# A change to a kernel

A Trainium2 kernel in raw Bass. Each change is traced through the code before it is run; then its result is given, and at the end why.

## The inputs

The reference program's inputs, by name, type and shape:

~~~text
L0_attn_x: float32 [8, 1024, 256]
L0_attn_Wq: float32 [256, 256]
L0_attn_bq: float32 [256]
L0_attn_Wk: float32 [256, 256]
L0_attn_bk: float32 [256]
L0_attn_Wv: float32 [256, 256]
L0_attn_bv: float32 [256]
L0_attn_Wp: float32 [256, 256]
L0_attn_bp: float32 [256]
L0_attn_rel_bias_table: float32 [32, 16]
L0_ffn_col_emb: float32 [16, 256]
L0_ffn_gate_w1: float32 [256, 128]
L0_ffn_gate_b1: float32 [128]
L0_ffn_gate_w2: float32 [128, 16]
L0_ffn_gate_b2: float32 [16]
L0_ffn_W_cols: float32 [16, 256, 64]
L0_ffn_b_cols: float32 [16, 64]
L0_ffn_proj_w: float32 [1024, 256]
L0_ffn_proj_b: float32 [256]
L0_ffn_ln_g: float32 [256]
L0_ffn_ln_b: float32 [256]
~~~

## The kernel

This version passes the check below. Parts that the changes do not touch are left out, as marked.

~~~python
from contextlib import ExitStack
import numpy as np
import concourse.bass as bass
from concourse import mybir
from concourse.alu_op_type import AluOpType as ALU
F32 = mybir.dt.float32
BF16 = mybir.dt.bfloat16
ACT = mybir.ActivationFunctionType
AX = mybir.AxisListType
P = 128
B, T, C = 8, 1024, 256
H, D = 16, 16
GH = 4
NG = H // GH
NT = T // P
CT = 2
CH = CT * P
NC = T // CH
KC = C // P
# ... lines 20 to 28 left out
LEAD = NG + 1
HALF = 512
EXTRA = E
QKV = 3 * C + EXTRA
STEPS = [
# ... lines 34 to 38 left out
SLOTS = NS * GH
BIASED = [0, 1, 2, 6, 7, 8, 9]
# ... lines 41 to 47 stand in the diff
    ([(2, 0, 128, 0), (3, 0, 256, 256)], [("far", 2, 0, 128, 1, 1), ("far", 3, 256, 256, 1, 1)]),
    ([(4, 384, 640, 0), (5, 512, 768, 256)], [("near", 4, 0), ("near", 5, 256)]),
# ... lines 50 to 54 left out
ALL_ROWS = [(h, k) for ks in (EARLY, LATE) for h in range(GH) for k in ks]
FIRST_LATE = (0, LATE[0])
MIDDLE, LAST = (3, 5, 6), (4, 7, 8, 9)
FIRST_ROWS = [(h, k) for ks in (EARLY, MIDDLE, LAST) for h in range(GH) for k in ks]
# ... lines 59 to 69 left out
BESIDE = {1: [('columns', 3)],
# ... lines 71 to 81 left out
          15: [('qk_begun', 1)],
          16: [('qk', 1)],
# ... lines 84 to 95 stand in the diff
          35: [('project_begun', 1)],
# ... lines 97 to 123 stand in the diff
    for at, (stage, arg) in enumerate(plan):
        if first <= at < last:
            dve = 8 if (stage, arg) == ("columns", C_PIECES - 1) else DVE_TIME.get(stage, 0)
# ... lines 127 to 129 left out
    for at, p in enumerate(plan):
# ... lines 131 to 141 left out
NEEDS = {"qk_begun": "x_turn", "qk": "x_turn", "v": "x_turn", "hidden": "x_turn",
         "project_begun": "y_turn", "project": "y_turn",
         "y_turn": "o_turn", "y2_stats": "columns"}
class Order:
    def __init__(self):
# ... lines 147 to 154 stand in the diff
            needs = self.used["hidden"]
        if stage == "pv":
            needs = self.used["score", arg]
        self.stages.append((stage, g, arg, self.banks, self.rings, needs))
        ringed = stage in ("score", "neurons", "hidden")
        self.used[stage] = self.rings if ringed else self.banks
# ... lines 161 to 195 left out
        for stage, arg in plan:
# ... lines 197 to 203 left out
def prologue():
# ... lines 205 to 209 left out
        for stage in BETWEEN:
# ... lines 211 to 215 left out
    def spread(stages, rows):
        done = 0
        for at, (stage, g, arg) in enumerate(stages):
            o.add(stage, g, arg)
            upto = len(rows) * (at + 1) // len(stages)
            for row in rows[done:upto]:
                o.add("row", -1, row)
            done = upto
    def each(g, text):
        return [(stage, g, int(arg[0]) if arg else None) for stage, *arg in map(str.split, text.split(", "))]
    for stage in FIRST:
# ... lines 227 to 230 left out
    between(-4, {"next v 1": [("load_q", -2, None), ("load_k", -2, None)]})
    between(-3, {"next v 1": [("load_part", -2, 2)]})
    early, last = GH * len(EARLY), GH * len(LAST)
# ... lines 234 to 245 stand in the diff
def layer_kernel(nc, a, out):
    ctx = ExitStack()
    with ctx:
        def sb(name, shape, dt=F32):
            return ctx.enter_context(nc.sbuf_tensor(name, shape, dt))
        def pb(name, shape, dt=F32):
            return ctx.enter_context(nc.psum_tensor(name, shape, dt))
        def sem(name):
            return ctx.enter_context(nc.semaphore(name))
        kept_d = nc.dram_tensor("kept_d", (B, NC, P, 2, CT * C), F32, kind="Internal").ap()
        parts_d = nc.dram_tensor("parts_d", (B, 3, 2 * KC, P, T), BF16, kind="Internal").ap()
# ... lines 257 to 262 stand in the diff
        w_qkv = sb("w_qkv", [P, KC, QKV])
        w_out = sb("w_out", [P, KC, C])
        w_hid = sb("w_hid", [P, KC, P])
# ... lines 266 to 272 stand in the diff
        b_proj = sb("b_proj", [P, C])
        gain = sb("gain", [P, C])
# ... lines 275 to 281 stand in the diff
        x = sb("x", [P, 2, CT, C])
        stats = sb("stats", [P, CT, 6])
# ... lines 284 to 291 left out
        ffn_t = again[:, 1, :].rearrange("p (k n) -> p k n", n=CH)
# ... lines 293 to 302 stand in the diff
        gate_in = sb("gate_in", [P, CT, E])
# ... lines 304 to 325 left out
        maxima = sb("maxima", [P, 3, GH * NT])
        shift = sb("shift", [P, GH * NT])
        shift_l = sb("shift_l", [P, 2, GH * NT])
# ... lines 329 to 334 stand in the diff
        y_t = sb("y_t", [P, KC, CH])
# ... lines 336 to 339 left out
        bank_pair = [pb(f"bank{i}", [P, 512]) for i in range(2)]
        setup_in = sem("setup_in")
        qk_weights_in = sem("qk_weights_in")
# ... lines 343 to 345 left out
        turn_step = sem("turn_step")
        quarter_in = sem("quarter_in")
        columns_in = sem("columns_in")
        filled = sem("filled")
        embedded = sem("embedded")
        rest_bias = sem("rest_bias")
        cast = sem("cast")
# ... lines 353 to 357 left out
        bank_filled = [sem(f"bank_filled{i}") for i in range(2)]
        bank_drained = [sem(f"bank_drained{i}") for i in range(2)]
# ... lines 360 to 371 left out
        kept_out = sem("kept_out")
# ... lines 373 to 383 stand in the diff
        rest_out = sem("rest_out")
# ... lines 385 to 414 left out
        def bank_use(bank_n, use):
            return (use + bank_n[1]) % 2, bank_n[0] + (use + bank_n[1]) // 2
# ... lines 417 to 433 left out
        def loaded_group(b, g):
            tb, tg = (0, g + 2) if g < 0 else (b, g + 2) if g + 2 < NG else (b + 1, g + 2 - NG)
            return tb, tg, tb * NG + tg
        def wait(eng, s, value):
            if not isinstance(value, int) or value > 0:
# ... lines 439 to 460 stand in the diff
            def every(ap1d, n):
                return bass.AP(ap1d.tensor, 0, [[0, P], [1, n]])
            x_v = a["x"].rearrange("b (c t p) f -> b c p t f", c=NC, p=P)
            out_v = out.rearrange("b (c t p) f -> b c p t f", c=NC, p=P)
            def load_x(fb, c):
                wait(sp, xn_ready, fb * NC + c - 1)
# ... lines 467 to 479 stand in the diff
                (rank[:, :], every(a["rank"], E)),
                (b_proj[:, :], every(a["proj_b"], C)), (gain[:, :], every(a["ln_g"], C)),
# ... lines 482 to 484 left out
            late_weights += [
                (w_out[:, :, :], a["Wp"].rearrange("(k p) n -> p k n", p=P)),
                (w_proj[:, :, :], a["proj_w"].rearrange("(m p) n -> p m n", p=P)),
# ... lines 488 to 501 stand in the diff
            sp.wait_ge(offsets_out, 16)
            for r in (1, 0):
                sp.dma_start(sheared_d[r], bass.AP(offsets_d.tensor, r * (H * N_OFF + P),
                                                   [[N_OFF, H], [0, SHEARED], [1, SHEAR]])).then_inc(sheared, 16)
            def load_late(first, last):
                with nc.allow_non_contiguous_dma(reason="one bias per partition, once"):
                    for dst, src in late_weights[first:last]:
                        sp.dma_start(dst, src).then_inc(columns_in, 16)
            def load_near(r, near, first, last, landed):
                for p in range(0, P, SHEARED):
                    sp.dma_start(near[p:p + SHEARED, first:last, :],
# ... lines 513 to 523 stand in the diff
                    fb, c, n = chunk_of(b, g)
                    i, use = bank_use(bank_n, banks)
                    bank = bank_pair[i]
                    tile_n = ring_n[0] + rings
                    ab, ag, gi = next_group(b, g)
                    if stage == "load_q":
                        tb, tg, ti = loaded_group(b, g)
                        for i in range(3):
                            sp.wait_ge(parts_out[i], tb * (NC * 16) + NC // 2 * 16)
# ... lines 533 to 543 left out
                    elif stage == "load":
                        tb, tg, ti = loaded_group(b, g)
# ... lines 546 to 553 left out
                    elif stage == "load_part":
# ... lines 555 to 557 left out
                        alone(sp)
# ... lines 559 to 565 stand in the diff
                            load_near(1, near_rows, GH, H, near_in)
                            load_near(0, near_cols, GH, H, near_in)
                    elif stage == "load_v":
                        tb, tg, ti = loaded_group(b, g)
                        sp.wait_ge(v_out, (tb + 1) * (NC * 16))
                        alone(sp)
                        wait(sp, v_aug_ready, ti)
# ... lines 573 to 589 left out
                    elif stage == "middle" and arg == 1:
                        for i, ready in enumerate((hi_ready, mid_ready, lo_ready)):
                            sp.wait_ge(ready, n * CT + CT)
# ... lines 593 to 598 stand in the diff
                        mb, mc, m = ffn_of(b, g, 2)
                        sp.wait_ge(kept_out, m * 16)
                        alone(sp)
                        wait(sp, moments2_ready, m)
# ... lines 603 to 642 left out
            sp.wait_ge(v_out, B * NC * 16)
            sp.wait_ge(rest_out, B * NC * 16)
            sp.wait_ge(kept_out, (B * NC - 1) * 16)
        @block.gpsimd
        def _(pool):
            fills = [(y2[BUCKETS:BUCKETS + 1, 0, 0:H], LOWEST), (power[:, :], -0.5), (maxima[:, :, :], LOWEST)]
            fills += [(stack_k[i][STACK:STACK + 3], 1.0) for i in range(2)]
            assert len(fills) == FILLS
# ... lines 651 to 656 stand in the diff
            pool.tensor_tensor(norm[0:E, 2, 0:1], norm[0:E, 1, 0:1], power[0:E, 0:1], ALU.pow) \
                .then_inc(embedded, 1)
            pool.wait_ge(embedded, 4)
            def body(stages, b, bank_n, ring_n):
                for stage, g, arg, banks, rings, needs in stages:
                    fb, c, n = chunk_of(b, g)
                    i, use = bank_use(bank_n, banks)
                    bank = bank_pair[i]
# ... lines 665 to 701 left out
                    elif stage == "skip":
# ... lines 703 to 709 left out
                        wait(pool, kept_in, m * 16)
                        for t in range(CT):
# ... lines 712 to 730 stand in the diff
                        for t in range(CT):
                            ins = pool.tensor_tensor(rest[:, t, :], rest[:, t, :], b_rest[:, :], ALU.add)
                        ins.then_inc(rest_ready, 1)
                    elif stage == "middle":
# ... lines 735 to 742 stand in the diff
                        pool.wait_ge(v_in_done, gi * 16 + 16)
                        wait(pool, probs_used, (gi - 1) * NS + PROBS)
# ... lines 745 to 760 left out
        def _(act):
            act.sem_inc(bank_drained[0], 1)
            act.sem_inc(bank_drained[1], 1)
            act.sem_inc(ring_drained, RING)
            act.sem_inc(o_out, 1)
            act.dma_start(qk[0:BUCKETS + 1, :, :], a["offset_picks"]).then_inc(setup_in, 16)
# ... lines 767 to 772 stand in the diff
                act.wait_ge(bank_filled[r], 1)
                act.activation(y[0:H, 2 * r:2 * r + 2, :].rearrange("h a c -> h (a c)"), bank_pair[r][0:H, :],
# ... lines 775 to 781 stand in the diff
            act.activation(pick[:, :], act_t[0:E, 1:5, :].rearrange("p m n -> p (m n)"), ACT.Copy) \
                .then_inc(cast, 1)
            act.wait_ge(cast, 3)
            act.sem_inc(bank_drained[0], 1)
            act.sem_inc(bank_drained[1], 1)
            def body(stages, b, bank_n, ring_n):
                for stage, g, arg, banks, rings, needs in stages:
                    fb, c, n = chunk_of(b, g)
                    i, use = bank_use(bank_n, banks)
                    bank = bank_pair[i]
# ... lines 792 to 819 left out
                    elif stage == "hidden":
# ... lines 821 to 823 left out
                        act.activation(hid_t[:, :], ring[(rings + ring_n[1]) % RING][:, 0:CH], ACT.Gelu,
                                       bias=b_hid[:, 0:1]).then_inc(ring_drained, 1)
                    elif stage == "gate":
                        act.wait_ge(bank_drained[i], use + 2)
                        act.activation(gate_th[:, :, :], gate_in[:, :, :], ACT.Tanh, scale=0.5) \
                            .then_inc(tanh_ready, 1)
# ... lines 830 to 849 stand in the diff
                    elif stage == "shift_turn":
                        act.wait_ge(bank_filled[i], use + 1)
                        wait(act, shift_in, gi * 48)
                        act.activation(shift_t[:, :], bank[:, :].bitcast(BF16)[0:3 * GH * NT, 0:P], ACT.Copy) \
                            .then_inc(bank_drained[i], 1)
# ... lines 855 to 863 left out
                    elif stage == "y_turn":
# ... lines 865 to 869 left out
                        ins.then_inc(bank_drained[i], 1)
            run(act, body)
        @block.tensor
        def _(pe):
            pe.wait_ge(setup_in, SETUP_LOADS * 16)
            pe.wait_ge(filled, 1)
            for r in range(2):
# ... lines 877 to 883 stand in the diff
                                   ident[0:E, 0:E])
            ins.then_inc(bank_filled[0], 1)
            pe.wait_ge(cast, 3)
            pe.nop().then_inc(bank_filled[1], 1)
            pe.sem_inc(probs_used, PROBS)
            def body(stages, b, bank_n, ring_n):
                for stage, g, arg, banks, rings, needs in stages:
                    fb, c, n = chunk_of(b, g)
                    i, use = bank_use(bank_n, banks)
                    bank = bank_pair[i]
# ... lines 894 to 948 left out
                    elif stage == "x_turn":
                        pe.wait_ge(xn_ready, n + 1)
                        for t in range(CT):
                            for k in range(KC):
                                ins = pe.transpose(bank[:, (t * KC + k) * P:(t * KC + k + 1) * P],
# ... lines 954 to 968 stand in the diff
                        pe.wait_ge(ring_drained, tile_n + 1)
                        for k in range(KC):
# ... lines 971 to 973 left out
                    elif stage == "gate":
                        pe.wait_ge(ring_drained, ring_n[0] + (needs + (1 + RING)))
# ... lines 976 to 989 stand in the diff
                        for t in range(CT):
                            ins = pe.transpose(bank[0:E, t * P:(t + 1) * P], others[:, t, :], ident[:, :])
                        ins.then_inc(bank_filled[i], 1)
                    elif stage == "shift_turn":
                        pe.wait_ge(shift_step, gi * 6 + 6)
                        pe.transpose(bank[:, :].bitcast(BF16)[0:3 * GH * NT, 0:P],
                                     shift_p[:, :, :].rearrange("p r j -> p (r j)"), ident_b[:, :]) \
                            .then_inc(bank_filled[i], 1)
# ... lines 998 to 1035 left out
                    elif stage in ("project_begun", "project"):
# ... lines 1037 to 1040 left out
                        if stage == "project":
                            ins.then_inc(bank_filled[i], 1)
            run(pe, body)
        @block.vector
        def _(dve):
            dve.sem_inc(rows_drained, 2)
            dve.sem_inc(inv_ready, 1)
# ... lines 1048 to 1063 stand in the diff
            def body(stages, b, bank_n, ring_n):
                for stage, g, arg, banks, rings, needs in stages:
                    fb, c, n = chunk_of(b, g)
                    i, use = bank_use(bank_n, banks)
                    bank = bank_pair[i]
# ... lines 1069 to 1151 left out
                    elif stage == "center":
                        dve.wait_ge(rstd_ready, n + 1)
                        wait(dve, kept_out, (n - 1) * 16)
                        for t in range(CT):
# ... lines 1156 to 1188 stand in the diff
                                          ALU.mult, ALU.add).then_inc(bank_drained[i], 1)
                    elif stage == "gate":
                        dve.wait_ge(bank_filled[i], use + 1)
                        dve.tensor_tensor(gate_in[:, :, :], bank[:, 0:CT * E].rearrange("p (t e) -> p t e", e=E),
                                          b_gate[:, :].rearrange("p (o e) -> p o e", o=1)
                                          .to_broadcast((P, CT, E)), ALU.add).then_inc(bank_drained[i], 1)
# ... lines 1195 to 1219 left out
                    elif stage == "mask_turn":
                        dve.wait_ge(share_ready, n + 1)
                        dve.tensor_reduce(total[:, :], shares[:, :, :], AX.X, ALU.add).then_inc(chosen, 1)
# ... lines 1223 to 1235 stand in the diff
                        dve.wait_ge(weight_ready, m + 1)
# ... lines 1237 to 1241 left out
                        ins.then_inc(bank_drained[i], 1)
                    elif stage == "y2_stats":
                        i, use = bank_use(bank_n, needs)
# ... lines 1245 to 1261 left out
                    elif stage == "project":
                        dve.wait_ge(bank_filled[i], use + 1)
                        dve.wait_ge(rest_in_done[arg % 2], projected(b, g) * (NC // 2 * 16) + (arg // 2 + 1) * 16)
                        sum_ = result[:, arg % 2].rearrange("p t n -> p (t n)")
# ... lines 1266 to 1273 stand in the diff
FILLS = 5
# ... lines 1275 to 1287 left out
    cos, sin = np.cos(angle).astype(f), np.sin(angle).astype(f)
    rotary = np.stack([cos, sin, -sin], axis=1).reshape(NT, P, 3, D // 2).transpose(1, 0, 2, 3)
# ... lines 1290 to 1312 left out
    arrays, args = {}, {}
# ... lines 1314 to 1316 left out
        args[name] = nc.dram_tensor(f"in_{name}_dram", arr.shape, mybir.dt.from_np(arr.dtype),
                                    kind="ExternalInput").ap()
# ... lines 1319 to 1322 left out
~~~

## The check

Each version is built for the chip and then run in the instruction-level simulator with its race detector on. The run must end, and the outputs must be finite and agree with the reference within bounds. A version can fail by a data race, a semaphore race, a deadlock, NaN or inf, wrong values, a read of memory that it has not written, or a refusal by the build. The simulator fills memory that was never written with NaN and refuses most reads of bytes that still belong to an earlier tile.

## Change 1, to the kernel above

~~~diff
--- before.py
+++ after.py
@@ -41,7 +41,7 @@
 LAST_STEP = (2, NS - 1)
 RING = 3
 PROBS = 4
-SETUP = 2
+SETUP = 4
 ROW_TILES = [
     ([(0, 0, 128, 0), (1, 0, 256, 256)], [("near", 0, 0), ("near", 1, 256)]),
     ([(2, 128, 384, 0), (3, 256, 512, 256)], [("near", 2, 0), ("near", 3, 256)]),
@@ -84,12 +84,12 @@
           17: [('hidden', None)],
           19: [('v', 1)],
           21: [('gate', None), ('o_turn', 0)],
-          23: [('qk_turn', 0)],
+          23: [('cast', 0)],
           25: [('left', 0), ('middle', 0)],
           26: [('y_turn', 0)],
           28: [('load_k', None), ('project_begun', 0)],
           29: [('project', 0)],
-          30: [('qk_turn', 1)],
+          30: [('cast', 1)],
           31: [('left', 1)],
           32: [('y_turn', 1)],
           34: [('middle', 1)],
@@ -97,27 +97,27 @@
           37: [('project', 1)]}
 OPENING = [("columns", 0), ("columns", 1), ("columns", 2)]
 NEURONS = [("neurons", (k, m)) for k in range(EM // N_PIECES) for m in range(N_PIECES)]
-FIRST = ["stats", "center", "x_turn", "qk_begun 0", "qk 0", "turn 0", "qk_begun 1", "qk 1", "turn 1", "v 0", "v 1",
+FIRST = ["stats", "center", "x_turn", "qk_begun 0", "qk 0", "qk_begun 1", "qk 1", "turn 1", "v 0", "v 1",
          "hidden", "gate"]
-BETWEEN = ["next center", "choose", "next x_turn", "qk_turn 0", "left 0", "middle 0", "later stats", "tie",
-           "next qk_begun 0", "next qk 0", "qk_turn 1", "left 1", "next turn 0", "choice", "middle 1",
+BETWEEN = ["next center", "choose", "next x_turn", "cast 0", "left 0", "middle 0", "later stats", "tie",
+           "next qk_begun 0", "next qk 0", "cast 1", "left 1", "choice", "middle 1",
            "next qk_begun 1", "next qk 1", "next turn 1", "mask_turn", "next v 0", "next v 1", "next hidden",
            "next gate"]
 CLOSING = [("load", None), ("load_v", None), ("neurons", (0, 0)), ("neurons", (0, 1)), ("pv", NS - 1), ("o_out", 1),
            ("neurons", (1, 0)), ("neurons", (1, 1)), ("neurons", (2, 0)), ("shift", None),
            ("stats", None), ("choose", None), ("neurons", (2, 1)), ("neurons", (3, 0)), ("finish", None),
            ("neurons", (3, 1)), ("tie", None), ("o_turn", 1), ("shift_turn", None), ("center", None)]
-FRONT = {"x_turn", "qk_begun", "qk", "v", "hidden", "gate", "choose", "tie", "qk_turn", "left", "middle"}
+FRONT = {"x_turn", "qk_begun", "qk", "v", "hidden", "gate", "choose", "tie", "cast", "left", "middle"}
 FRONT_AHEAD = {"stats", "center"}
 FRONT_BEHIND = {"choice", "mask_turn"}
 FFN = {"ffn_in", "skip", "neurons"}
 FFN_LATER = {"columns", "y2_stats", "finish", "rest_in"}
-BANKED = {"x_turn", "qk", "v", "gate", "qk_turn", "mask_turn", "o_turn", "shift_turn",
+BANKED = {"x_turn", "qk", "v", "gate", "mask_turn", "o_turn", "shift_turn",
           "columns", "y_turn", "project"}
 PE_TIME = {"score": 2, "pv": 9, "columns": 9, "neurons": 10, "x_turn": 4, "qk": 9, "v": 9, "qk_begun": 9,
-           "project_begun": 9, "hidden": 9, "qk_turn": 4, "mask_turn": 2, "o_turn": 4, "y_turn": 4,
+           "project_begun": 9, "hidden": 9, "mask_turn": 2, "o_turn": 4, "y_turn": 4,
            "project": 9}
-DVE_TIME = {"score": 2, "center": 7, "qk": 6, "v": 5, "gate": 1, "choose": 3, "tie": 4, "choice": 3,
+DVE_TIME = {"score": 2, "center": 7, "v": 5, "gate": 1, "choose": 3, "tie": 4, "choice": 3,
             "y2_stats": 10, "mask_turn": 3, "left": 6, "o_turn": 6, "project": 6, "finish": 7, "stats": 10}
 def with_rows(plan, first, last, rows):
     spare, most = [], 0
@@ -147,8 +147,6 @@
         self.stages, self.banks, self.rings, self.used = [], 0, 0, {}
     def add(self, stage, g, arg=None):
         needs = self.used.get(NEEDS.get(stage))
-        if stage in ("left", "middle"):
-            needs = self.used["qk_turn", arg]
         if stage == "turn":
             needs = self.used["qk", arg]
         if stage == "gate":
@@ -234,12 +232,12 @@
     rows = FIRST_ROWS[:early], FIRST_ROWS[early:-last], FIRST_ROWS[-last:]
     neurons = [[(stage, g, arg) for stage, arg in NEURONS] for g in (-2, -1)]
     columns = [("columns", -1, k) for k in range(C_PIECES)]
-    spread(each(-2, "qk_turn 0, left 0, middle 0, qk_turn 1, left 1, middle 1") + [("load_part", -2, 3)], [])
+    spread(each(-2, "cast 0, left 0, middle 0, cast 1, left 1, middle 1") + [("load_part", -2, 3)], [])
     spread(neurons[0] + each(-1, "center"), rows[0])
     spread(each(-2, "choose, load_v") + each(-1, "x_turn, qk_begun 0, qk 0") + each(-2, "tie")
            + each(-1, "qk_begun 1, qk 1") + each(-2, "choice") + each(-1, "v 0, v 1, load_q, load_k, rest_in")
            + each(-2, "mask_turn") + each(-1, "hidden, gate"), rows[1])
-    spread(columns + each(-1, "choose, qk_turn 0, left 0, middle 0, y2_stats, ffn_in, qk_turn 1, left 1, middle 1, tie, "
+    spread(columns + each(-1, "choose, cast 0, left 0, middle 0, y2_stats, ffn_in, cast 1, left 1, middle 1, tie, "
                           "load, skip, widen, load_v") + [("stats", 0, None)] + neurons[1][:4], rows[2])
     spread([("shift", -1, None)] + neurons[1][4:] + each(-1, "finish, shift_turn") + [("center", 0, None)], [])
     return o
@@ -257,6 +255,7 @@
         v_d = nc.dram_tensor("v_d", (B, P, NT, C), F32, kind="Internal").ap()
         rest_d = nc.dram_tensor("rest_d", (B, P, NT, C), F32, kind="Internal").ap()
         offsets_d = nc.dram_tensor("offsets_d", (2, H, N_OFF), F32, kind="Internal").ap()
+        turns_d = nc.dram_tensor("turns_d", (NC, P, 2, CH), F32, kind="Internal").ap()
         sheared_d = nc.dram_tensor("sheared_d", (2, H, SHEARED, SHEAR), F32, kind="Internal").ap()
         ident = sb("ident", [P, P])
         ident_b = sb("ident_b", [P, P], BF16)
@@ -266,7 +265,8 @@
         w_gate = sb("w_gate", [P, E])
         w_cols = sb("w_cols", [P, KC, E * N])
         w_proj = sb("w_proj", [P, EM, C])
-        b_qkv = sb("b_qkv", [P, 3 * C])
+        b_qk = sb("b_qk", [P, 2 * KC])
+        b_v = sb("b_v", [P, C])
         b_gate = sb("b_gate", [P, E])
         b_hid = sb("b_hid", [P, 1])
         b_cols = sb("b_cols", [P, EM])
@@ -275,7 +275,7 @@
         b_rest = sb("b_rest", [P, C])
         rank = sb("rank", [P, E])
         power = sb("power", [P, CT])
-        rotary = sb("rotary", [P, NT, 3, D // 2])
+        turns = sb("turns", [P, 2, 2, CH])
         pick = sb("pick", [E, EM * P], BF16)
         near_rows = sb("near_rows", [P, H, 2 * P])
         near_cols = sb("near_cols", [P, H, 2 * P])
@@ -293,10 +293,9 @@
         def normed(g):
             return (skip, ffn_t) if g == -LEAD else (xn, xn_t)
         rest = sb("rest", [P, CT, C])
-        qk = sb("qk", [P, CT, 2 * C])
-        rot = sb("rot", [P, CT, 2 * C])
+        qk = sb("qk", [P, 2, KC, CH])
+        rot = sb("rot", [P, 2, KC, CH])
         parts = [sb(f"part{i}", [P, 2 * KC, CH], BF16) for i in range(3)]
-        left = sb("left", [P, 2 * KC, P])
         v = sb("v", [P, CT, C])
         like = sb("like", [P, CT, E])
         hid_t = sb("hid_t", [P, CH])
@@ -329,6 +328,10 @@
         shift_p = sb("shift_p", [P, 3, GH * NT], BF16)
         shift_t = sb("shift_t", [3 * GH * NT, P], BF16)
         probs = sb("probs", [P, PROBS, GH, HALF])
+        rotary = probs[:, 0, 0, 0:NT * 3 * (D // 2)].rearrange("p (t k e) -> p t k e", k=3, e=D // 2)
+        w_raw = probs[:, 1, 0:2, :].rearrange("p r (k n) -> p r k n", n=C)
+        tables = probs[:, 2, :, :]
+        angles = probs[:, 3, :, :].rearrange("p a n -> p (a n)")
         o_sb = sb("o_sb", [P, HALF])
         inv = sb("inv", [P, 4, GH])
         y = sb("y", [P, NT, C])
@@ -373,11 +376,16 @@
         kept_in = sem("kept_in")
         x_again = sem("x_again")
         rest_ready = sem("rest_ready")
+        sorted_ready = [sem(f"sorted_ready{i}") for i in range(2)]
+        angles_ready = sem("angles_ready")
+        turns_out = sem("turns_out")
+        turns_in = [sem(f"turns_in{i}") for i in range(2)]
         rope_step = sem("rope_step")
         rot_ready = sem("rot_ready")
         v_ready = sem("v_ready")
         hi_ready = sem("hi_ready")
         mid_ready = sem("mid_ready")
+        left_ready = sem("left_ready")
         lo_ready = sem("lo_ready")
         parts_out = [sem(f"parts_out{i}") for i in range(3)]
         v_out = sem("v_out")
@@ -439,22 +447,24 @@
                 eng.wait_ge(s, value)
         def alone(eng):
             eng.sem_inc(counted, 1)
-        def turned(c, t, k, n):
-            return rotary[:, c * CT + t, k, :].rearrange("p (g h e) -> p g h e", g=1, h=1) \
-                .to_broadcast((P, n, GH, D // 2))
-        def swaps(t, c, lanes):
-            n = (lanes.stop - lanes.start) // (GH * D)
-            q5 = qk[:, t, lanes].rearrange("p (g h s e) -> p g h s e", h=GH, s=2, e=D // 2)
-            r5 = rot[:, t, lanes].rearrange("p (g s e h) -> p g h s e", h=GH, s=2, e=D // 2)
-            return [(ALU.mult, (r5[:, :, :, s, :], q5[:, :, :, 1 - s, :], turned(c, t, 2 - s, n))) for s in range(2)]
-        def by_cos(t, c, lanes):
-            n = (lanes.stop - lanes.start) // D
-            q4 = qk[:, t, lanes].rearrange("p (h s e) -> p h s e", s=2, e=D // 2)
-            return q4, q4, rotary[:, c * CT + t, 0, :].rearrange("p (h s e) -> p h s e", h=1, s=1) \
-                .to_broadcast((P, n, 2, D // 2))
-        def added(t, lanes):
-            r4 = rot[:, t, lanes].rearrange("p (g d h) -> p g h d", h=GH, d=D)
-            return r4, qk[:, t, lanes].rearrange("p (g h d) -> p g h d", h=GH, d=D), r4
+        def ropes(n, r):
+            return n if n < NC else NC + 2 * (n - NC) + r
+        def rotated(eng, n, r):
+            if r == 1 and n < NC:
+                eng.wait_ge(turn_step, n * 3 + 3)
+            else:
+                eng.wait_ge(rot_ready, ropes(n, r) + 1)
+        def by_sin(n, r):
+            return [(rot[:, r, s, :], qk[:, r, 1 - s, :], turns[:, n % 2, 1, :], ALU.mult) for s in range(KC)]
+        def by_cos(n, r):
+            cos = turns[:, n % 2, 0, :].rearrange("p (o t) -> p o t", o=1).to_broadcast((P, KC, CH))
+            return qk[:, r], qk[:, r], cos, ALU.mult
+        def added(r):
+            return [(rot[:, r, s, :], qk[:, r, s, :], rot[:, r, s, :], op) for s, op in enumerate((ALU.subtract, ALU.add))]
+        def sort_weights(eng, r):
+            for k in range(KC):
+                eng.tensor_copy(w_qkv[:, k, r * C:(r + 1) * C].rearrange("p (s e h) -> p s e h", s=2, h=H),
+                                w_raw[:, r, k, :].rearrange("p (h s e) -> p s e h", s=2, h=H)).then_inc(sorted_ready[r], 1)
         block = ctx.enter_context(nc.Block())
         @block.sync
         def _(sp):
@@ -467,13 +477,14 @@
                 alone(sp)
                 sp.dma_start(x[:, c % 2], x_v[fb, c]).then_inc(x_in[c % 2], 16)
             qk_weights = [
-                (w_qkv[:, :, 0:C], a["Wq"].rearrange("(k p) n -> p k n", p=P)),
-                (w_qkv[:, :, C:2 * C], a["Wk"].rearrange("(k p) n -> p k n", p=P)),
-                (b_qkv[:, 0:C], every(a["bq"], C)), (b_qkv[:, C:2 * C], every(a["bk"], C)),
-                (rotary[:, :, :, :], a["rotary"])]
+                (w_raw[:, 0, :, :], a["Wq"].rearrange("(k p) n -> p k n", p=P)),
+                (w_raw[:, 1, :, :], a["Wk"].rearrange("(k p) n -> p k n", p=P))]
+            qk_weights += [(b_qk[:, r * KC + s:r * KC + s + 1],
+                            bass.AP(a[name].tensor, s * (D // 2), [[1, D // 2], [D, H], [1, 1]]))
+                           for r, name in enumerate(("bq", "bk")) for s in range(KC)]
             first_weights = [
                 (w_qkv[:, :, 2 * C:3 * C], a["Wv"].rearrange("(k p) n -> p k n", p=P)),
-                (b_qkv[:, 2 * C:3 * C], every(a["bv"], C)),
+                (b_v[:, :], every(a["bv"], C)),
                 (w_hid[:, :, :], a["gate_w1"].rearrange("(k p) n -> p k n", p=P)),
                 (b_hid[:, :], a["gate_b1"].rearrange("(p o) -> p o", o=1)),
                 (w_gate[:, :], a["gate_w2"]), (b_gate[:, :], every(a["gate_b2"], E)),
@@ -488,14 +499,23 @@
                 (b_cols[:, :], bass.AP(a["b_cols"].tensor, 0, [[1, P], [P, EM]]))]
             assert (len(qk_weights), len(first_weights), len(late_weights)) == (QK_LOADS, LOADS, LATE_LOADS)
             load_x(0, 0)
-            for dst, src in qk_weights:
-                sp.dma_start(dst, src).then_inc(qk_weights_in, 16)
+            with nc.allow_non_contiguous_dma(reason="one bias per partition, once"):
+                for dst, src in qk_weights:
+                    sp.dma_start(dst, src).then_inc(qk_weights_in, 16)
             load_x(0, 1)
             with nc.allow_non_contiguous_dma(reason="one bias per partition, once"):
                 for dst, src in first_weights:
                     sp.dma_start(dst, src).then_inc(weights_in, 16)
             sp.sem_inc(result_out[0], 16)
             sp.sem_inc(result_out[1], 16)
+            def load_turns(n):
+                sp.dma_start(turns[:, n % 2], turns_d[n % NC]).then_inc(turns_in[n % 2], 16)
+            for i in range(2):
+                sp.wait_ge(bank_drained[i], 4)
+            sp.dma_start(turns_d.rearrange("c p k n -> p c (k n)"), tables).then_inc(turns_out, 16)
+            sp.wait_ge(turns_out, 16)
+            load_turns(0)
+            load_turns(1)
             sp.wait_ge(offsets_made, 2)
             sp.dma_start(offsets_d.rearrange("r h n -> h r n"),
                          y[0:H, 0:4, :].rearrange("h (r a) c -> h r (a c)", r=2)).then_inc(offsets_out, 16)
@@ -513,11 +533,13 @@
                                  bass.AP(sheared_d.tensor, (r * H + first) * SHEARED * SHEAR + P - r - p,
                                          [[SHEAR - 1, SHEARED], [SHEARED * SHEAR, last - first], [1, 2 * P]])) \
                         .then_inc(landed, 16)
+            def part_of(tb, i, at, tg, times):
+                return bass.AP(parts_d.tensor, (((tb * 3 + i) * 2 * KC + at) * P + tg * GH) * T + times.start,
+                               [[H * T, D], [T, GH], [1, times.stop - times.start]])
             def load_half(tb, tg, part, of, at, stack, landed):
-                lanes = slice((tg % 2) * GH * D, (tg % 2 + 1) * GH * D)
                 times = slice(part * HALF, (part + 1) * HALF)
                 for r in range(2 * 3):
-                    src = parts_d[tb, of[r], at + tg // 2, lanes, times].rearrange("(d h) t -> d h t", d=D)
+                    src = part_of(tb, of[r], at, tg, times)
                     sp.dma_start(stack[tg % 2][r * D:(r + 1) * D, :, times], src).then_inc(landed[tg % 2], 16)
             def body(stages, b, bank_n, ring_n):
                 for stage, g, arg, banks, rings, needs in stages:
@@ -559,7 +581,7 @@
                         times = slice(arg * CH, (arg + 1) * CH)
                         for of, at, stack in ((Q_PARTS, 0, stack_q), (K_PARTS, KC, stack_k)):
                             for r in range(2 * 3):
-                                src = parts_d[0, of[r], at, 0:GH * D, times].rearrange("(d h) t -> d h t", d=D)
+                                src = part_of(0, of[r], at, 0, times)
                                 sp.dma_start(stack[0][r * D:(r + 1) * D, :, times], src).then_inc(landed, 16)
                         if arg == NC - 1:
                             load_near(0, near_cols, 0, GH, near_in)
@@ -593,6 +615,8 @@
                             alone(sp)
                             sp.dma_start(parts_d[fb, i, :, :, c * CH:(c + 1) * CH].rearrange("q p t -> p q t"),
                                          parts[i][:, :, :]).then_inc(parts_out[i], 16)
+                        if n + 2 < B * NC:
+                            load_turns(n + 2)
                         if g < -2:
                             load_late(g + LEAD, g + LEAD + 1 if g < -3 else LATE_LOADS)
                     elif stage == "ffn_in":
@@ -651,6 +675,10 @@
             for k, (dst, value) in enumerate(fills):
                 wait(pool, filled, k)
                 pool.memset(dst, value).then_inc(filled, 1)
+            pool.wait_ge(filled, FILLS)
+            pool.wait_ge(qk_weights_in, QK_LOADS * 16)
+            sort_weights(pool, 0)
+            pool.wait_ge(sorted_ready[0], KC)
             pool.wait_ge(embedded, 1)
             pool.tensor_scalar(norm[0:E, 1, 0:1], norm[0:E, 0, 0:1], 1e-24, None, ALU.max).then_inc(embedded, 1)
             pool.wait_ge(embedded, 2)
@@ -712,19 +740,21 @@
                             ins = pool.tensor_tensor(skip[:, t, :], skip[:, t, :], b_proj[:, :], ALU.add)
                         ins.then_inc(skip_ready, 1)
                     elif stage == "qk":
-                        t = arg
+                        if arg == 1 and n < NC:
+                            continue
+                        k = ropes(n, arg)
                         pool.wait_ge(bank_drained[i], use + 2)
-                        if g == -LEAD and t == 0:
-                            pool.wait_ge(qk_weights_in, QK_LOADS * 16)
-                        wait(pool, hi_ready, n * CT + (t + 1 - CT))
-                        lanes = slice(0, C if g < -1 else 2 * C)
-                        for op, args in swaps(t, c, lanes):
-                            ins = pool.tensor_tensor(*args, op)
+                        pool.wait_ge(turns_in[n % 2], (n // 2 + 1) * 16)
+                        wait(pool, left_ready, n * KC + (arg + 1 - KC))
+                        for operands in by_sin(n, arg):
+                            ins = pool.tensor_tensor(*operands)
                         ins.then_inc(rope_step, 1)
-                        pool.wait_ge(rope_step, n * (2 * CT) + (2 * t + 1))
-                        pool.tensor_tensor(*by_cos(t, c, lanes), ALU.mult).then_inc(rope_step, 1)
-                        pool.wait_ge(rope_step, n * (2 * CT) + (2 * t + 2))
-                        pool.tensor_tensor(*added(t, lanes), ALU.add).then_inc(rot_ready, 1)
+                        pool.wait_ge(rope_step, 2 * k + 1)
+                        pool.tensor_tensor(*by_cos(n, arg)).then_inc(rope_step, 1)
+                        pool.wait_ge(rope_step, 2 * k + 2)
+                        for operands in added(arg):
+                            ins = pool.tensor_tensor(*operands)
+                        ins.then_inc(rot_ready, 1)
                     elif stage == "rest_in":
                         mb, mc, m = ffn_of(b, g, 1)
                         pool.wait_ge(x_again, (m + 1) * 16)
@@ -735,8 +765,8 @@
                         t = arg
                         pool.wait_ge(mid_ready, n * CT + (t + 1))
                         wait(pool, parts_out[2], n * 16)
-                        pool.tensor_tensor(parts[2][:, :, t * P:(t + 1) * P], left[:, :, :],
-                                           parts[1][:, :, t * P:(t + 1) * P], ALU.subtract).then_inc(lo_ready, 1)
+                        pool.tensor_tensor(parts[2][:, KC * t:KC * t + KC, :], qk[:, t],
+                                           parts[1][:, KC * t:KC * t + KC, :], ALU.subtract).then_inc(lo_ready, 1)
                     elif stage == "widen":
                         if g == -1:
                             pool.wait_ge(padded, PADS)
@@ -767,6 +797,7 @@
             act.dma_start(y2[0:BUCKETS, 0, 0:H], a["rel_bias_table"]).then_inc(setup_in, 16)
             act.dma_start(act_t[0:E, 0, :], a["col_emb"]).then_inc(setup_in, 16)
             act.dma_start(ident[:, :], a["ident"]).then_inc(setup_in, 16)
+            act.dma_start(rotary, a["rotary"]).then_inc(setup_in, 16)
             act.dma_start(act_t[0:E, 1:5, :].rearrange("p m n -> p (m n)"), a["pick"]).then_inc(setup_in, 16)
             act.wait_ge(setup_in, SETUP_LOADS * 16)
             for r in range(2):
@@ -775,7 +806,10 @@
                                ACT.Copy).then_inc(offsets_made, 1)
                 act.wait_ge(offsets_made, r + 1)
                 act.sem_inc(bank_drained[r], 1)
-            act.wait_ge(bank_filled[0], 2)
+            for j in range(NC):
+                act.wait_ge(bank_filled[j % 2], 2 + j // 2)
+                act.activation(tables[:, j, :], bank_pair[j % 2][:, :], ACT.Copy).then_inc(bank_drained[j % 2], 1)
+            act.wait_ge(bank_filled[0], SETUP)
             act.activation(w_qkv[:, :, 3 * C:QKV], bank_pair[0][:, 0:KC * E].rearrange("p (k e) -> p k e", e=E),
                            ACT.Copy).then_inc(cast, 1)
             act.activation(ident_b[:, :], ident[:, :], ACT.Copy).then_inc(cast, 1)
@@ -830,20 +864,24 @@
                     elif stage == "choice":
                         act.wait_ge(chosen, n * CHOSEN_STEPS + 4)
                         act.activation(shares[:, :, :], below[:, :, :], ACT.Exp).then_inc(share_ready, 1)
-                    elif stage == "qk_turn":
-                        t = arg
+                    elif stage == "qk":
                         act.wait_ge(bank_filled[i], use + 1)
+                        if g == -LEAD:
+                            act.wait_ge(qk_weights_in, QK_LOADS * 16)
+                        wait(act, lo_ready, n * KC + (arg + 1 - KC))
+                        for s in range(KC):
+                            ins = act.activation(qk[:, arg, s, :], bank[:, s * CH:(s + 1) * CH], ACT.Identity,
+                                                 bias=b_qk[:, arg * KC + s:arg * KC + s + 1])
+                        ins.then_inc(bank_drained[i], 1)
+                    elif stage == "cast":
+                        rotated(act, n, arg)
                         wait(act, parts_out[0], n * 16)
-                        act.activation(parts[0][:, :, t * P:(t + 1) * P],
-                                       bank[:, :].rearrange("p (q n) -> p q n", n=P), ACT.Copy) \
-                            .then_inc(hi_ready, 1)
+                        act.activation(parts[0][:, KC * arg:KC * arg + KC, :], rot[:, arg], ACT.Copy).then_inc(hi_ready, 1)
                     elif stage == "middle":
                         t = arg
-                        j, turned = bank_use(bank_n, needs)
-                        act.wait_ge(bank_drained[j], turned + 2)
+                        act.wait_ge(left_ready, n * KC + (t + 1))
                         wait(act, parts_out[1], n * 16)
-                        act.activation(parts[1][:, :, t * P:(t + 1) * P], left[:, :, :], ACT.Copy) \
-                            .then_inc(mid_ready, 1)
+                        act.activation(parts[1][:, KC * t:KC * t + KC, :], qk[:, t], ACT.Copy).then_inc(mid_ready, 1)
                     elif stage == "mask_turn":
                         act.wait_ge(bank_filled[i], use + 1)
                         act.activation(others_t[:, c, :], bank[0:E, 0:CH], ACT.Copy).then_inc(bank_drained[i], 1)
@@ -877,7 +915,16 @@
                 pe.wait_ge(bank_drained[r], 1)
                 pe.matmul(bank_pair[r][0:H, :], y2[0:BUCKETS + 1, 0, 0:H], qk[0:BUCKETS + 1, r, :],
                           start=True, stop=True).then_inc(bank_filled[r], 1)
-            pe.wait_ge(bank_drained[0], 2)
+            pe.wait_ge(angles_ready, 1)
+            for j in range(NC):
+                pe.wait_ge(bank_drained[j % 2], 2 + j // 2)
+                for k in range(2):
+                    for t in range(CT):
+                        at = (j * CT + t) * 2 + k
+                        ins = pe.transpose(bank_pair[j % 2][:, (k * CT + t) * P:(k * CT + t + 1) * P],
+                                           angles[:, at * P:(at + 1) * P], ident[:, :])
+                ins.then_inc(bank_filled[j % 2], 1)
+            pe.wait_ge(bank_drained[0], SETUP)
             pe.wait_ge(embedded, 4)
             for k in range(KC):
                 ins = pe.transpose(bank_pair[0][:, k * E:(k + 1) * E], y2n[0:E, 1, k * P:(k + 1) * P],
@@ -954,15 +1001,21 @@
                                                    normed(g)[0][:, t, k * P:(k + 1) * P], ident[:, :])
                         ins.then_inc(bank_filled[i], 1)
                     elif stage in ("qk_begun", "qk", "v"):
-                        cols = slice(2 * C, QKV) if stage == "v" else slice(0, 2 * C)
-                        if g == -LEAD and stage != "qk":
-                            pe.wait_ge(qk_weights_in, QK_LOADS * 16)
+                        if g == -LEAD and stage == "qk_begun":
+                            pe.wait_ge(sorted_ready[0], KC)
+                            pe.wait_ge(sorted_ready[1], KC)
                         if g == -LEAD and stage == "v":
                             pe.wait_ge(weights_in, LOADS * 16)
-                        for k in {"qk_begun": (0,), "qk": (1,), "v": (0, 1)}[stage]:
-                            ins = pe.matmul(bank[:, 0:cols.stop - cols.start],
-                                            normed(g)[1][:, k, arg * P:(arg + 1) * P], w_qkv[:, k, cols],
-                                            start=(k == 0), stop=(k == KC - 1))
+                        if stage == "v":
+                            for k in range(KC):
+                                ins = pe.matmul(bank[:, 0:QKV - 2 * C], normed(g)[1][:, k, arg * P:(arg + 1) * P],
+                                                w_qkv[:, k, 2 * C:QKV], start=(k == 0), stop=(k == KC - 1))
+                        else:
+                            half = 0 if stage == "qk_begun" else 1
+                            cols = (arg * KC + half) * P
+                            for k in range(KC):
+                                ins = pe.matmul(bank[:, half * CH:(half + 1) * CH], w_qkv[:, k, cols:cols + P],
+                                                normed(g)[1][:, k, :], start=(k == 0), stop=(k == KC - 1))
                         if stage != "qk_begun":
                             ins.then_inc(bank_filled[i], 1)
                     elif stage == "hidden":
@@ -976,14 +1029,6 @@
                         for t in range(CT):
                             ins = pe.matmul(bank[:, t * E:(t + 1) * E], hid_t[:, t * P:(t + 1) * P],
                                             w_gate[:, :], start=True, stop=True)
-                        ins.then_inc(bank_filled[i], 1)
-                    elif stage == "qk_turn":
-                        pe.wait_ge(rot_ready, n * CT + (arg + 1))
-                        if g < -1:
-                            pe.wait_ge(turn_step, (n * CT + arg + 1) * 3)
-                        for q in range(2 * KC):
-                            ins = pe.transpose(bank[:, q * P:(q + 1) * P], rot[:, arg, q * P:(q + 1) * P],
-                                               ident[:, :])
                         ins.then_inc(bank_filled[i], 1)
                     elif stage == "mask_turn":
                         pe.wait_ge(chosen, n * CHOSEN_STEPS + 7)
@@ -1048,16 +1093,21 @@
             for i in range(2):
                 dve.memset(v_aug[i][:, :, :, :], 0.0).then_inc(padded, 1)
             dve.wait_ge(setup_in, SETUP_LOADS * 16)
+            dve.tensor_copy(angles.rearrange("p (t k h) -> p t k h", t=NT, h=H),
+                            rotary[:, :, 0:2, :].rearrange("p t k (e o) -> p t (k e) o", o=1)
+                            .to_broadcast((P, NT, D, H))).then_inc(angles_ready, 1)
             emb = act_t[0:E, 0, :]
             dve.tensor_tensor_reduce(y2n[0:E, 0, :], emb, emb, 1.0, 0.0, ALU.mult, ALU.add,
                                      norm[0:E, 0, 0:1]).then_inc(embedded, 1)
             dve.wait_ge(padded, 2)
             for i in range(2):
                 dve.memset(v_aug[i][:, :, :, D:D + 1], 1.0).then_inc(padded, 1)
+            dve.wait_ge(qk_weights_in, QK_LOADS * 16)
+            sort_weights(dve, 1)
             dve.wait_ge(embedded, 3)
             dve.tensor_scalar(y2n[0:E, 1, :], emb, norm[0:E, 2, 0:1], None, ALU.mult).then_inc(embedded, 1)
             dve.wait_ge(filled, FILLS)
-            dve.wait_ge(bank_filled[0], 2)
+            dve.wait_ge(bank_filled[0], SETUP)
             dve.wait_ge(bank_filled[1], 1)
             def each(col):
                 return col.rearrange("p (t o) -> p t o", o=1).to_broadcast((P, CT, E))
@@ -1156,33 +1206,26 @@
                             ins = dve.tensor_scalar(normed(g)[0][:, t, :], x[:, c % 2, t, :], moments[:, t, 0:1],
                                                     rstd[:, t:t + 1], ALU.subtract, ALU.mult)
                         ins.then_inc(xn_ready, 1)
-                    elif stage == "qk":
-                        dve.wait_ge(bank_filled[i], use + 1)
-                        if g == -LEAD and arg == 0:
-                            dve.wait_ge(qk_weights_in, QK_LOADS * 16)
-                        wait(dve, rot_ready, n * CT + (arg + 1 - CT))
-                        if -LEAD < g < 0:
-                            dve.wait_ge(turn_step, ((n - 1) * CT + arg + 1) * 3)
-                        dve.tensor_tensor(qk[:, arg, :], bank[:, :], b_qkv[:, 0:2 * C], ALU.add) \
-                            .then_inc(bank_drained[i], 1)
                     elif stage == "turn":
                         i, use = bank_use(bank_n, needs)
-                        at = (n * CT + arg) * 3
                         dve.wait_ge(bank_drained[i], use + 2)
-                        wait(dve, hi_ready, n * CT + (arg + 1 - CT))
-                        for op, args in swaps(arg, c, slice(C, 2 * C)):
-                            ins = dve.tensor_tensor(*args, op)
+                        dve.wait_ge(turns_in[n % 2], (n // 2 + 1) * 16)
+                        wait(dve, left_ready, n * KC)
+                        for operands in by_sin(n, 1):
+                            ins = dve.tensor_tensor(*operands)
                         ins.then_inc(turn_step, 1)
-                        dve.wait_ge(turn_step, at + 1)
-                        dve.tensor_tensor(*by_cos(arg, c, slice(C, 2 * C)), ALU.mult).then_inc(turn_step, 1)
-                        dve.wait_ge(turn_step, at + 2)
-                        dve.tensor_tensor(*added(arg, slice(C, 2 * C)), ALU.add).then_inc(turn_step, 1)
+                        dve.wait_ge(turn_step, n * 3 + 1)
+                        dve.tensor_tensor(*by_cos(n, 1)).then_inc(turn_step, 1)
+                        dve.wait_ge(turn_step, n * 3 + 2)
+                        for operands in added(1):
+                            ins = dve.tensor_tensor(*operands)
+                        ins.then_inc(turn_step, 1)
                     elif stage == "v":
                         dve.wait_ge(bank_filled[i], use + 1)
                         if g == -LEAD and arg == 0:
                             dve.wait_ge(weights_in, LOADS * 16)
                         wait(dve, v_out, n * 16)
-                        dve.tensor_tensor(v[:, arg, :], bank[:, 0:C], b_qkv[:, 2 * C:3 * C], ALU.add) \
+                        dve.tensor_tensor(v[:, arg, :], bank[:, 0:C], b_v[:, :], ALU.add) \
                             .then_inc(v_ready, 1)
                         dve.wait_ge(norm_step, n * NORM_STEPS + 5)
                         dve.tensor_scalar(like[:, arg, :], bank[:, C:C + E], norm[:, 4, arg:arg + 1], 0.5,
@@ -1223,13 +1266,9 @@
                         dve.wait_ge(chosen, n * CHOSEN_STEPS + 8)
                         dve.reciprocal(weight[:, c, :], total[:, :]).then_inc(weight_ready, 1)
                     elif stage == "left":
-                        i, use = bank_use(bank_n, needs)
-                        bank = bank_pair[i]
-                        dve.wait_ge(hi_ready, n * CT + (arg + 1))
-                        wait(dve, lo_ready, n * CT + arg)
-                        dve.tensor_tensor(left[:, :, :], bank[:, :].rearrange("p (q n) -> p q n", n=P),
-                                          parts[0][:, :, arg * P:(arg + 1) * P], ALU.subtract) \
-                            .then_inc(bank_drained[i], 1)
+                        dve.wait_ge(hi_ready, n * KC + (arg + 1))
+                        dve.tensor_tensor(qk[:, arg], rot[:, arg], parts[0][:, KC * arg:KC * arg + KC, :], ALU.subtract) \
+                            .then_inc(left_ready, 1)
                     elif stage == "columns" and arg == C_PIECES - 1:
                         dve.wait_ge(bank_filled[i], use + 1)
                         mb, mc, m = ffn_of(b, g, 1)
@@ -1266,8 +1305,8 @@
                         dve.tensor_tensor(sum_, bank[:, :], sum_, ALU.add) \
                             .then_inc(bank_drained[i], 1)
             run(dve, body)
-SETUP_LOADS = 5
-QK_LOADS = 5
+SETUP_LOADS = 6
+QK_LOADS = 6
 LOADS = 11
 LATE_LOADS = KC + 3
 NEAR_LOADS = 3 * P // SHEARED
~~~

### Trace

1. Hunks in order.
- SETUP goes 2→4. The tables BESIDE, FIRST, BETWEEN, FRONT, BANKED and the times drop `qk_turn` or `turn 0`, and BESIDE, BETWEEN and FRONT gain `cast`.
- `Order.add` loses the needs of left and middle. The prologue is renamed to match.
- New DRAM `turns_d`. `b_qkv` splits into `b_qk` and `b_v`, and `turns` replaces `rotary`. `qk` and `rot` become [P,2,KC,CH], and `left` is gone.
- Four views are laid over `probs`.
- Semaphores `sorted_ready`, `angles_ready`, `turns_out`, `turns_in` and `left_ready` are new.
- New helpers `ropes`, `rotated`, `by_sin`, `by_cos`, `added`, `sort_weights`.
- SP gains bias loads, the table store, `load_turns` and `part_of`.
- Pool gains a weight sort and new rope code. ACT gains the table copy, the qk drain, cast and middle.
- PE gains angle transposes and swapped operands for qk. DVE gains angles, a sort, turn and left.
- SETUP_LOADS and QK_LOADS become 6.

2. Load counts. ACT issues offset_picks, bias table, col_emb, ident, rotary and pick, which is 6. The qk list holds 2 weights plus 2×2 biases, also 6. Both constants match.

3. Setup semaphores.
- `bank_drained` is 1 each at start and 2 each after the offset copies.
- PE trip j=0 waits bank 0 ≥2, and its fill makes `bank_filled[0]`=2. ACT waits 2 and drains to 3.
- j=1 does the same on bank 1. j=2 waits 3, fills to 3 and drains to 4. j=3 leaves bank 1 at filled 3, drained 4.
- PE then waits `bank_drained[0]` ≥ SETUP=4 and fills to 4, where ACT waits 4. The nop brings `bank_filled[1]` to 4, and the closing sem_incs give 5 drained each.
- Before the change the end state was 2 filled and 3 drained with SETUP=2, so the offset relation holds. The base of `bank_n` is left out.

4. Can setup deadlock?
- SP issues the weight loads before waiting `bank_drained[i] >= 4`. DVE gives `angles_ready` after `setup_in` alone.
- Pool waits `qk_weights_in`, then embedded 1 from DVE. DVE sorts, then waits embedded 3 from Pool.
- PE waits `angles_ready`, then embedded 4. No cycle appears.

5. Views over `probs` (4 slots of 2048 floats).
- rotary uses 8·3·8=192. `w_raw[:, r]` uses 512 of slot 1. tables uses 4·512. angles uses 8·2·8·16=2048. All fit and are disjoint.
- Could a later probability write overtake a reader? Tables are read by the DMA whose end SP awaits in `sp.wait_ge(turns_out, 16)` before `turns_in`. Every rope waits on `turns_in`, and scores follow the ropes through `parts_out`.
- `w_raw` readers raise `sorted_ready`, which PE awaits at the first `qk_begun`. The angle transposes end before `bank_filled`. These chains order the reuse.

6. Table values.
- The angles column is t·256 + k·128 + e·16 + h. Block `at=(j*CT+t)*2+k` is 128 wide, so transposition gives partition e·16+h and free index k·256 + t·128 + time.
- `turns_d` is (NC,P,2,CH), which matches. k=0 is cos and k=1 is sin.

7. Weight order.
- The sort sends (h s e) to (s e h). PE takes `cols=(arg*KC+half)*P`: q half 1 is 128..255 and k half 0 is 256..383.
- Output [128,256] goes at `half*CH`, so the bank holds 512 floats. The second half's `start` clears has_written bits over the whole bank.
- The Trainium skill's PSUM page says bits are cleared, not data, and half 0 has finished accumulating by then. The sum is kept.

8. Bias: offset s·8 with [[1,8],[16,16]] gives element h·16+s·8+e at partition e·16+h, as needed. The source shape is (8,16,1) and the destination (128,1), with equal counts. Does the builder accept that? Neither the code nor the Trainium skill says.
- The unchanged `act.dma_start(qk[0:BUCKETS + 1, :, :], a["offset_picks"])` now has a four-dimensional destination, and PE's `qk[0:BUCKETS+1, r, :]` is [.,2,256] against a [H,512] output. Byte order is unchanged. A build risk remains.

9. Rope formula. rot0=x1·sin and rot1=x0·sin, then qk·=cos, then rot0=x0cos−rot0 and rot1=x1cos+rot1. The old code used −sin for s=0 and sin for s=1, which agrees.

10. Rope counts.
- For n=0..3 Pool runs only arg 0, k=n. At n=3 it waits rope_step 7 and 8. At n=4 k=4,5 give waits 9,10,11,12, matched by two increments per k.
- `rotated` waits rot_ready 5 and 6 at n=4. For r=1, n=3 it waits turn_step 12, and DVE has made 3·4.

11. Reuse of `qk` and `rot`.
- ACT writes `qk[:,arg]` after lo_ready 2n+arg−1, the previous Pool read of that half. At n=1 these are 1 and 2.
- Pool writes `rot[:,arg]` after left_ready 2n+arg−1, and left itself follows hi_ready. DVE turn waits left_ready 2n.
- In BETWEEN, `middle 0` precedes `next qk 0`, and `left 1` and `middle 1` precede `next qk 1`, so these waits are met.

12. Reuse of `parts`.
- parts_out[0] alone does not show that left has read parts[0]. The next cast waits `rotated`, which follows the previous left. That closes arg 0, and arg 1 through turn_step or the Pool wait.
- parts[1] is read by Pool's lo. The next middle comes after left, rope, ACT qk and so lo_ready.

13. `turns` double buffer. load_turns(n+2) is issued after SP waits hi_ready 2n+2, which both casts reach only after all ropes of n. Waits are (n//2+1)·16: 16 for n=0,1, 32 for 2,3, and 256 for 31. The last load is n=31 because of `n + 2 < B * NC`. Each parity has one load in flight.

14. `n < NC`, `n % 2` and the list index `turns_in[n % 2]` need a Python integer. `wait` tests `isinstance(value, int)`, so some values may once have been symbolic. `run` and `chunk_of` are left out, so this stays an open build risk.

15. part_of: stride H·T over d gives (s·128+e·16)·T, since 128=8·16. Head tg·4+h has stride T. `at` 0 and KC select q and k. The last element is in range.

16. Engine rules. Pool touches only SBUF in rope, sort and lo. PSUM is read by ACT in fp32. The qk bank is drained once, by the last activation of ACT, whose queue is strict FIFO. Space: 2048+768+3072 bytes go, 16+1024+4096 come, so it shrinks by 752.

17. Weighing. Counts, layouts and reuse close on the printed lines. The riskiest new access is the reload of `turns`, closed by SP's `sp.wait_ge(ready, n * CT + CT)`. What remains is refusal by the build over step 8's shapes or step 14's integer n, neither shown to happen. The forecast is a pass, with the build as the main alternative.

Verdict before the run: it passes the check (chance of passing: 69 in 100).

### Result

The version passed the check.

## Why change 1 passed

A near version failed with a data race:

~~~text
RaceCondition: Serialization hazard (Pool instruction with Q7 core 0 writing SBUF partitions 96-111 then Pool instruction with Q7 core 6 writing SBUF partitions 96-111): the earlier instruction is Pool instruction #9 and engine Pool is only synchronized with Pool instructions through #8 when the current instruction issues; two Q7 cores both reading, or both writing, the same 16 SBUF partitions at the same time can corrupt data and hang the Pool engine (seen on trn2 hardware). Make the Pool engine wait for the earlier instruction's completion before it issues the current one.
Earlier instruction:
[cut]
~~~

From that version to this one:

~~~diff
--- before.py
+++ after.py
@@ -377,5 +377,5 @@
         x_again = sem("x_again")
         rest_ready = sem("rest_ready")
-        sorted_ready = sem("sorted_ready")
+        sorted_ready = [sem(f"sorted_ready{i}") for i in range(2)]
         angles_ready = sem("angles_ready")
         turns_out = sem("turns_out")
@@ -465,5 +465,5 @@
             for k in range(KC):
                 eng.tensor_copy(w_qkv[:, k, r * C:(r + 1) * C].rearrange("p (s e h) -> p s e h", s=2, h=H),
-                                w_raw[:, r, k, :].rearrange("p (h s e) -> p s e h", s=2, h=H)).then_inc(sorted_ready, 1)
+                                w_raw[:, r, k, :].rearrange("p (h s e) -> p s e h", s=2, h=H)).then_inc(sorted_ready[r], 1)
         block = ctx.enter_context(nc.Block())
         @block.sync
@@ -676,6 +676,8 @@
                 wait(pool, filled, k)
                 pool.memset(dst, value).then_inc(filled, 1)
+            pool.wait_ge(filled, FILLS)
             pool.wait_ge(qk_weights_in, QK_LOADS * 16)
             sort_weights(pool, 0)
+            pool.wait_ge(sorted_ready[0], KC)
             pool.wait_ge(embedded, 1)
             pool.tensor_scalar(norm[0:E, 1, 0:1], norm[0:E, 0, 0:1], 1e-24, None, ALU.max).then_inc(embedded, 1)
@@ -1001,5 +1003,6 @@
                     elif stage in ("qk_begun", "qk", "v"):
                         if g == -LEAD and stage == "qk_begun":
-                            pe.wait_ge(sorted_ready, 2 * KC)
+                            pe.wait_ge(sorted_ready[0], KC)
+                            pe.wait_ge(sorted_ready[1], KC)
                         if g == -LEAD and stage == "v":
                             pe.wait_ge(weights_in, LOADS * 16)
~~~

The tightest place is Pool's setup. The fill loop issues `wait(pool, filled, k)` before fill k, so with `FILLS = 5` it reaches only 4 and the last memset is never awaited there. That memset writes `stack_k[1][STACK:STACK + 3]`. `STACK` is not printed, but the loads below it fill 6·16 = 96 rows, so it likely starts at partition 96, where Q7 core 0 serves 96-111.

The new `sort_weights(pool, 0)` starts at partition 0, so core 6 serves 96-111. The message reports this pair of cores. The rule, from the message, is that two cores must not both write the same 16 partitions without a completion wait between the instructions.

`pool.wait_ge(filled, FILLS)`, absent in the near version, orders them. Before the change no sort followed the fills. Pool's next printed setup operations touch `norm[0:E, ...]`, which start at partition 0.

The same edit adds `pool.wait_ge(sorted_ready[0], KC)` after the sort. Splitting the semaphore keeps DVE's increments from meeting that wait. No run shows that second wait to be needed.

On a chip. No chip run of this version is shown, and a pass in the simulator leaves that open.

The trace in hindsight. The forecast was right, but no step examined the hazard that the near version hit. Step 16 checked only memories and operands for Pool's sort and set nothing against the preceding memset. Step 4 listed Pool's waits without `filled` at FILLS.



The pass settles step 8's doubt about the bias shapes and the four-dimensional `qk` destination, and step 14's about an integer n. Step 3's base of `bank_n` and step 5's link from `parts_out` to the scores rested partly on left-out lines; the simulator pass supports both.

To carry over. When a change adds a full-width Pool instruction after one that starts at a nonzero partition, map each instruction's Q7 cores from its own start partition, and check that Pool waits for the completion of the last earlier one, not just the one before it.
